# A change to a kernel

A Trainium2 kernel in raw Bass. Each change is traced through the code before it is run; then its result is given, and at the end why.

## The inputs

From the reference program:

~~~python
kernel_name = 'mk_gnn_preln_d2_gnn_r8_460af6'
~~~

The reference program's inputs, by name, type and shape:

~~~text
x: float32 [1250, 512]
src: int32 [21250]
dst: int32 [21250]
node_vec1: float32 [1250, 1]
L0_gnn_f_w1: float32 [64, 16]
L0_gnn_f_b1: float32 [16]
L0_gnn_f_w2: float32 [16, 16]
L0_gnn_f_b2: float32 [16]
L0_gnn_s1_w: float32 [4, 16, 512]
L0_gnn_s1_b: float32 [4, 512]
L0_gnn_b1_w: float32 [4, 16, 512]
L0_gnn_b1_b: float32 [4, 512]
L0_gnn_wq: float32 [4, 512, 512]
L0_gnn_bq: float32 [4, 512]
L0_gnn_wk: float32 [4, 512, 512]
L0_gnn_bk: float32 [4, 512]
L0_gnn_wv: float32 [4, 512, 512]
L0_gnn_bv: float32 [4, 512]
L0_gnn_wo: float32 [4, 512, 512]
L0_gnn_bo: float32 [4, 512]
L0_gnn_s2_w: float32 [4, 16, 512]
L0_gnn_s2_b: float32 [4, 512]
L0_gnn_b2_w: float32 [4, 16, 512]
L0_gnn_b2_b: float32 [4, 512]
L0_gnn_m_w1: float32 [4, 512, 512]
L0_gnn_m_b1: float32 [4, 512]
L0_gnn_m_w2: float32 [4, 512, 512]
L0_gnn_m_b2: float32 [4, 512]
L1_gnn_W1: float32 [512, 512]
L1_gnn_b1: float32 [512]
L1_gnn_W2: float32 [512, 512]
L1_gnn_b2: float32 [512]
~~~

## The kernel

This version passes the check below. Parts that the changes do not touch are left out, as marked.

~~~python
from contextlib import ExitStack
import concourse.bass as bass
from concourse import mybir
ALU = mybir.AluOpType
ACT = mybir.ActivationFunctionType
F32 = mybir.dt.float32
F32R = mybir.dt.float32r
F16 = mybir.dt.float16
BF16 = mybir.dt.bfloat16
I32 = mybir.dt.int32
AX_X = mybir.AxisListType.X
N = 1250
D = 512
E = 21250
L = 4
H = 4
DH = D // H
C = 16
NFREQ = 32
T = 125
NT = N // T
W = 2 * T
NC = NT // 2
KD = D // 128
EC = E // T
QUAD = 4
ECP = EC + QUAD
KC = 96
UNITS = 2 * H
EPS = 1e-5
SCALE = DH ** -0.5
BIG = 1e38
FLOOR = 1e30
MAGIC = 1.5 * 2.0 ** 23
COLS = [(0, 512), (512, 1024), (1024, N)]
PIECES = [(0, 4), (4, 8), (8, NT)]
AHEAD = 2
AHEAD_OF = "sb y yT yTp zC v_e ct ct_t ct_e bst_out bmask bdone ttr Te zt zB zct k_e Tp cnt_out q_st qg wa vt".split()
LOW_ROWS = 112
def build(nc, x, src, dst, node_vec1, f_w1, f_b1, f_w2, f_b2, s1_w, s1_b, b1_w, b1_b, wq, bq, wk, bk, wv, bv,
          wo, bo, s2_w, s2_b, b2_w, b2_b, m_w1, m_b1, m_w2, m_b2, g_W1, g_b1, g_W2, g_b2, out):
    counts_dram = nc.dram_tensor("counts_scratch", [N, N], F32, kind="Internal").ap()
    q_dram = nc.dram_tensor("q_scratch", [NC, 128, KD * W], F32, kind="Internal").ap()
    bias_dram = nc.dram_tensor("edge_bias_scratch", [N, N], F32, kind="Internal").ap()
    with ExitStack() as ctx:
        at = [(nc.sbuf_base + 31) // 32 * 32]
        def place(name, shape, dt, where):
            return nc.alloc_sbuf_tensor_at(name, shape, dt, offset=where)
        def region(nbytes):
            start = at[0]
            at[0] += (nbytes + 31) // 32 * 32
            assert at[0] <= nc.sbuf_usable_end, at[0]
            return start
        def sb(name, shape, dt=F32):
            n = 1
            for k in shape[1:]:
                n *= k
            return place(name, shape, dt, region(n * (2 if dt in (F16, BF16) else 4)))
        def sem(name):
            return ctx.enter_context(nc.semaphore(name))
# ... lines 61 to 63 left out
        V = place("V", [T, 2, NT, D], F32R, r_kv + 2 * 4 * KD * N)
        pbuf = sb("pbuf", [T, 2 * N])
        P = pbuf[:, :].rearrange("p (b n) -> p b n", b=2)
# ... lines 67 to 69 left out
        PT = place("PT", [T, 2, 2, NT, W], F32R, r_pt)
        wa = place("wa", [128, 3, 2, KD, D], F32R, r_pt)
        WV, WK, WQ = (wa[:, i] for i in range(3))
# ... lines 73 to 76 left out
        WO = wm[:, 0]
# ... lines 78 to 108 left out
        deg = sb("deg", [T, NT])
        dis = sb("dis", [T, NT])
        dis0 = sb("dis0", [T, NT])
        dis_a = sb("dis_a", [T, NT])
        dis_b = sb("dis_b", [T, NT])
        def packer(start, end):
            cur = [start]
            def pack(name, shape, dt=F32):
                here = cur[0]
                n = 1
                for k in shape[1:]:
                    n *= k
                cur[0] += (n * (2 if dt in (F16, BF16) else 4) + 31) // 32 * 32
                assert cur[0] <= end + 31, (name, cur[0] - start)
                return place(name, shape, dt, here)
            return pack
        kv_end = r_kv + 2 * 4 * (KD * N + NT * D)
        late = packer(r_kv, kv_end)
        counts = late("counts", [T, NT, N])
# ... lines 128 to 177 left out
        ps = ctx.enter_context(nc.psum_tensor("ps", [128, 8, 512], F32))
# ... lines 179 to 195 left out
        def rows(ap2):
            return ((0, LOW_ROWS), (LOW_ROWS, T))
        def settled(eng):
            eng.sem_inc(s["settled"], 1)
        @block.sync
        def _(sp):
# ... lines 202 to 215 left out
            def load_w(slot, w, name):
                sp.dma_start(slot, w.rearrange("(k p) n -> p k n", p=128)).then_inc(s[name], 16)
            def lay(w, l):
                return w[bass.ds(l, 1)].rearrange("a k n -> (a k) n") if not isinstance(l, int) else w[l]
            def row(b, l):
                return b[bass.ds(l, 1), :] if not isinstance(l, int) else b[l:l + 1, :]
            def load_attn(l, to):
                load_w(to[:, 0], lay(wv, l), "ldA")
                load_w(to[:, 1], lay(wk, l), "ldA")
                load_w(to[:, 2], lay(wq, l), "ldA")
                sp.dma_start(bvb[:, :], row(bv, l).to_broadcast([T, D])).then_inc(s["ldA"], 16)
            def load_ln(l, sw, sbias, bw, bbias):
                for q in (0, 32, 64):
                    sp.dma_start(lnw[q:q + C, 0, :], lay(sw, l)).then_inc(s["ldLN"], 16)
                    sp.dma_start(lnw[q + C:q + C + 1, 0, :], row(sbias, l)).then_inc(s["ldLN"], 16)
                    sp.dma_start(lnw[q:q + C, 1, :], lay(bw, l)).then_inc(s["ldLN"], 16)
                    sp.dma_start(lnw[q + C:q + C + 1, 1, :], row(bbias, l)).then_inc(s["ldLN"], 16)
            def load_o(l):
                load_w(WO, lay(wo, l), "ldO")
                sp.dma_start(bob[:, :], row(bo, l).to_broadcast([T, D])).then_inc(s["ldO"], 16)
            def load_m(l):
                load_w(wm[:, 1], lay(m_w1, l), "ldM")
                load_w(wm[:, 2], lay(m_w2, l), "ldM")
                sp.dma_start(b2b[:, :], row(m_b2, l).to_broadcast([T, D])).then_inc(s["ldM"], 16)
            def load_bias(g, u):
                for a, b in ((0, LOW_ROWS), (LOW_ROWS, T)):
                    start = g * W + u * T + a
                    view = bias_dram[bass.ds(start, b - a), :] if not isinstance(g, int) else bias_dram[start:start + b - a, :]
                    sp.dma_start(bt[a:b, u, :], view).then_inc(s[f"st{u}"], 16)
            def q_view(c):
                return q_dram[c] if isinstance(c, int) else q_dram[bass.ds(c, 1)].rearrange("a p n -> (a p) n")
# ... lines 247 to 249 left out
            load_ln(0, s1_w, s1_b, b1_w, b1_b)
            by_tile = [d.rearrange("(a p) m -> p a m", p=T) for d in (counts_dram, bias_dram)]
            with sp.Fori(0, NT) as t:
                sp.wait_ge(s["ct_e"], AHEAD + 3 * (t + 1))
                sp.dma_start(by_tile[0][:, :, bass.ds(t * T, T)], cblk[:, :, :]).then_inc(s["cnt_out"], 16)
                sp.wait_ge(s["bdone"], AHEAD + t + 1)
                sp.dma_start(by_tile[1][:, :, bass.ds(t * T, T)], blk_bias[:, :, :]).then_inc(s["bst_out"], 16)
# ... lines 257 to 259 left out
            def load_x(c):
                for u in range(2):
                    sp.dma_start(xs[:, u, :], x[(2 * c + u) * T:(2 * c + u + 1) * T, :]).then_inc(s["g_x"], 16)
            def layer(l, last):
                with sp.Fori(0, NC) as c:
                    sp.wait_ge(s["q_e"], KD * (l * NC + c + 1))
                    sp.dma_start(q_view(c), qc_flat).then_inc(s["q_st"], 16)
                sp.wait_ge(s["q_mm"], KD * NC * (l + 1))
                settled(sp)
                for u in range(2):
                    load_bias(0, u)
                sp.wait_ge(s["q_st"], AHEAD + 16 * NC * (l + 1))
                settled(sp)
                sp.dma_start(qc_flat, q_view(0)).then_inc(s["q_ld"], 16)
                sp.wait_ge(s["lnS"], 2 * l + 1)
                settled(sp)
                load_ln(l, s2_w, s2_b, b2_w, b2_b)
                with sp.Fori(0, NC - 1) as g:
                    G = l * NC + g
                    sp.wait_ge(s["qg"], AHEAD + H * (G + 1))
                    sp.dma_start(qc_flat, q_view(g + 1)).then_inc(s["q_ld"], 16)
                    for u in range(2):
                        sp.wait_ge(s["ttr"], AHEAD + (UNITS * G + UNITS - 1 + u))
                        load_bias(g + 1, u)
                sp.wait_ge(s["lnS"], 2 * l + 2)
                settled(sp)
                if not last:
                    load_ln(l + 1, s1_w, s1_b, b1_w, b1_b)
                sp.wait_ge(s["PV"], H * NC * (l + 1))
                settled(sp)
                if not last:
                    load_attn(l + 1, wa_raw)
                else:
                    load_w(wa_raw[:, 0], g_W1, "ldA")
                    sp.dma_start(bvb[:, :], g_b2.rearrange("(a n) -> a n", a=1).to_broadcast([T, D])).then_inc(s["ldA"], 16)
                    load_x(0)
                sp.wait_ge(s["zB"], AHEAD + (2 * NC * (l + 1)))
                settled(sp)
                if not last:
                    load_o(l + 1)
                sp.wait_ge(s["zC"], AHEAD + (2 * NC * (l + 1)))
                if not last:
                    load_m(l + 1)
                else:
                    sp.wait_ge(s["wa"], AHEAD + 3 * L + 1)
                    load_w(W2[:, :, :], g_W2, "ldG")
            with sp.Fori(0, L - 1) as l:
                layer(l, False)
            layer(L - 1, True)
            for c in range(1, NC):
                sp.wait_ge(s["g_xz"], c)
                load_x(c)
            sp.wait_ge(s["cnt_out"], AHEAD + 16 * NT)
            for t in range(NT):
                sp.dma_start(counts[:, t, :], counts_dram[t * T:(t + 1) * T, :]).then_inc(s["g_cnt"], 16)
            for t in range(NT):
                sp.wait_ge(s["g_fz"], t + 1)
                sp.dma_start(out[t * T:(t + 1) * T, :], z[:, t, :]).then_inc(s["g_out"], 16)
            sp.wait_ge(s["g_out"], 16 * NT)
        @block.gpsimd
        def _(pool):
            g = nc.gpsimd
            for name in AHEAD_OF:
                pool.sem_inc(s[name], AHEAD)
            g.memset(ident[:, :], 0.0).then_inc(s["ident"], 1)
            pool.wait_ge(s["ident"], 1)
            g.affine_select(out=ident[:, :], in_=ident[:, :], compare_op=ALU.not_equal, fill=1.0, base=0,
                            pattern=[[-1, 128]], channel_multiplier=1).then_inc(s["ident"], 1)
            g.iota(iota_i[:, :], pattern=[[1, N]], base=0, channel_multiplier=0).then_inc(s["consts"], 1)
            pool.wait_ge(s["consts"], 1)
            g.iota(low_i[:, 0:NT], pattern=[[T, NT]], base=0, channel_multiplier=0).then_inc(s["consts"], 1)
            pool.wait_ge(s["consts"], 2)
            g.iota(low_i[:, NT:NT + 1], pattern=[[0, 1]], base=0, channel_multiplier=1).then_inc(s["consts"], 1)
            pool.wait_ge(s["consts"], 3)
            g.iota(freq_i[0:NFREQ, :], pattern=[[0, 1]], base=1, channel_multiplier=1).then_inc(s["consts"], 1)
            pool.wait_ge(s["consts"], 4)
            g.iota(freq_i[NFREQ:2 * NFREQ, :], pattern=[[0, 1]], base=1, channel_multiplier=1).then_inc(s["consts"], 1)
            pool.wait_ge(s["consts"], 5)
            g.memset(offs[0:NFREQ, :], 0.0).then_inc(s["consts"], 1)
# ... lines 339 to 355 left out
            def split_wa(raw, l, i, loads=64):
                n = 3 * l + i
                pool.wait_ge(s["ldA"], 64 * l + loads)
                settled(pool)
                g.tensor_copy(wa[:, i, 0], raw[:, i]).then_inc(s["wa_hi"], 1)
                pool.wait_ge(s["wa_hi"], n + 1)
                settled(pool)
                g.tensor_tensor(wa[:, i, 1], raw[:, i], wa[:, i, 0].bitcast(F32), ALU.subtract).then_inc(s["wa"], 1)
# ... lines 364 to 367 left out
            def split_ln(i):
                pool.wait_ge(s["ldLN"], 192 * (i + 1))
                pool.wait_ge(s["sb"], AHEAD + NC * i)
                settled(pool)
                g.tensor_copy(lnS[:, :, :], lnw[:, :, :]).then_inc(s["lnhi"], 1)
                pool.wait_ge(s["lnhi"], i + 1)
                settled(pool)
                q = slice(32, 32 + C + 1)
                g.tensor_tensor(lnS[q, :, :], lnw[q, :, :], lnS[q, :, :].bitcast(F32), ALU.subtract).then_inc(s["lnS"], 1)
                pool.wait_ge(s["lnS"], i + 1)
                settled(pool)
            def cond_chunk(f, c):
                pool.wait_ge(s["sb"], AHEAD + f)
                settled(pool)
                g.tensor_copy(condc[:, :], condS[:, bass.ds(c * W, W)].bitcast(F32)).then_inc(s["condc"], 1)
# ... lines 383 to 385 left out
            with pool.Fori(0, NT) as t:
# ... lines 387 to 395 left out
                settled(pool)
                g.tensor_tensor(blk_bias[:, :, :], blk_mask[:, :, :], blk_ln[:, :, :], ALU.add).then_inc(s["bdone"], 1)
            def q_head(G, h):
                pool.wait_ge(s["q_ld"], 16 * (G + 1))
                settled(pool)
                g.tensor_copy(qg[:, 0, h, :], qc[:, h, :]).then_inc(s["qgh"], 1)
                pool.wait_ge(s["qgh"], H * G + h + 1)
                settled(pool)
                g.tensor_tensor(qg[:, 1, h, :], qc[:, h, :], qg[:, 0, h, :].bitcast(F32), ALU.subtract).then_inc(s["qg"], 1)
            def v_split(l, c):
                for u in range(2):
                    i = 2 * (l * NC + c) + u
                    pool.wait_ge(s["vt"], AHEAD + i + 1)
                    settled(pool)
                    vh = V[:, 0, bass.ds(2 * c + u, 1), :].rearrange("p a d -> p (a d)")
                    vl = V[:, 1, bass.ds(2 * c + u, 1), :].rearrange("p a d -> p (a d)")
                    g.tensor_copy(vh, ztmp[:, u, :]).then_inc(s["vhi"], 1)
                    pool.wait_ge(s["vhi"], i + 1)
                    g.tensor_tensor(vl, ztmp[:, u, :], vh.bitcast(F32), ALU.subtract).then_inc(s["v_e"], 1)
            def layer(l, last):
                with pool.Fori(0, NC - 1) as c:
                    cond_chunk(2 * NC * l + c + 1, c + 1)
                    v_split(l, c)
                pool.wait_ge(s["v_mm"], NC * (l + 1))
                settled(pool)
                q_head(l * NC, 0)
                v_split(l, NC - 1)
                for h in range(1, H):
                    q_head(l * NC, h)
                with pool.Fori(0, NC - 1) as g_:
                    G = l * NC + g_
                    for h in range(H):
                        pool.wait_ge(s["S"], UNITS * G + 2 * h + 2)
                        q_head(G + 1, h)
                split_ln(2 * l + 1)
                for c in range(NC):
                    cond_chunk(2 * NC * l + NC + c, c)
                    if c >= 2 and not (last and c > 2):
                        split_wa(wa_raw, l + 1, c - 2, 32 if last else 64)
                if not last:
                    split_ln(2 * l + 2)
                    cond_chunk(2 * NC * (l + 1), 0)
            pool.wait_ge(s["cnt_out"], AHEAD + 16 * NT)
            with pool.Fori(0, L - 1) as l:
                layer(l, False)
# ... lines 441 to 444 left out
        def _(act):
            sc = nc.scalar
            act.wait_ge(s["consts"], 14)
            act.wait_ge(s["emb_f"], 1)
            sc.activation(embT[:, :], phr[:, :], ACT.Sin, scale=6.2831850).then_inc(s["emb"], 1)
            act.wait_ge(s["emb_h"], 3)
            act.wait_ge(s["small_ld"], 16 * 5)
            sc.activation(h1T[:, :], psf[0:C, 0:N], ACT.Silu, bias=fb[:, 0:1]).then_inc(s["h1"], 1)
            sc.preload_act_table_set("natural_log_exp_and_others")
            for i, (a, b) in enumerate(COLS):
                act.wait_ge(s["cond_mm"], 3)
                sc.activation(condT[0:C, a:b], psf[0:C, 2048 + a:2048 + b], ACT.Identity, bias=fb[:, 1:2]).then_inc(s["condT"], 1)
            act.wait_ge(s["i_st"], 2)
            sc.activation(dis_a[:, :], mv_all[:, :, 1], ACT.Ln, bias=eps[:, :]).then_inc(s["i_st"], 1)
            act.wait_ge(s["i_st"], 3)
            sc.activation(dis0[:, :], dis_a[:, :], ACT.Exp, scale=-0.5).then_inc(s["i_st"], 1)
            act.wait_ge(s["i_st"], 9)
            for t in range(NT):
                sc.activation(z[:, t, :], z[:, t, :], ACT.Relu, bias=dis_b[:, t:t + 1], scale=dis[:, t:t + 1]).then_inc(s["z0"], 1)
            with act.Fori(0, NT) as t:
                act.wait_ge(s["ct_mm"], t + 1)
                act.wait_ge(s["ct_t"], AHEAD + 3 * t)
                sc.activation(ct, ps_S, ACT.Copy, accum_out=deg[:, bass.ds(t, 1)]).then_inc(s["ct"], 1)
                act.wait_ge(s["cnt_out"], AHEAD + 16 * t)
                act.wait_ge(s["bmask"], AHEAD + t)
                for p, (a, b) in enumerate(PIECES):
# ... lines 471 to 473 left out
                act.wait_ge(s["bmax"], t + 1)
                sc.activation(blk_ln[:, :, :], blk_max[:, :, :], ACT.Ln).then_inc(s["bln"], 1)
            def rsqrt0(f):
                act.wait_ge(s["stats"], f + 1)
                sc.activation(lnv[:, :], mv[:, :, 1], ACT.Ln, bias=eps[:, :]).then_inc(s["lnv"], 1)
                act.wait_ge(s["lnv"], f + 1)
                sc.activation(r0[:, :], lnv[:, :], ACT.Exp, scale=-0.5).then_inc(s["r0"], 1)
            def yT_out(f):
                for a in range(2):
                    act.wait_ge(s["yTp"], AHEAD + 2 * f + a + 1)
                    sc.activation(yT[:, 0, 2 * a:2 * a + 2].rearrange("p k n -> p (k n)"), ps_yT[:, a, 0:2 * W],
                                  ACT.Copy).then_inc(s["yThi"], 1)
            def q_out(l, c):
                act.wait_ge(s["q_st"], AHEAD + 16 * (l * NC + c))
                act.wait_ge(s["qg"], AHEAD + H * NC * l)
                for j in range(KD):
                    act.wait_ge(s["q_mm"], KD * (l * NC + c) + (j | 1) + 1)
                    sc.activation(qc[:, j, :], ps_q[:, j // 2, (j % 2) * W:(j % 2 + 1) * W], ACT.Identity,
                                  bias=cols[:, bass.ds(l * KD + j, 1)], scale=SCALE).then_inc(s["q_e"], 1)
            def k_out(l, c):
                for j in range(KD):
                    act.wait_ge(s["k_mm"], KD * (l * NC + c) + (j | 1) + 1)
                    sc.activation(kT[:, 0, j, bass.ds(c * W, W)], ps_yT[:, j // 2, (j % 2) * W:(j % 2 + 1) * W], ACT.Identity,
                                  bias=cols[:, bass.ds(l * KD + (L * KD + j), 1)]).then_inc(s["khi"], 1)
            def h_out(l, c):
                for j in range(KD):
                    act.wait_ge(s["h_mm"], KD * (l * NC + c) + (j | 1) + 1)
                    for o, name in ((hT[:, 0, j, :], "hhi"), (qc[:, j, :], "hraw")):
                        sc.activation(o, ps_q[:, j // 2, (j % 2) * W:(j % 2 + 1) * W], ACT.Relu,
                                      bias=cols[:, bass.ds(2 * L * KD + l * KD + j, 1)]).then_inc(s[name], 1)
            def split_m(l):
                act.wait_ge(s["ldM"], 48 * (l + 1))
                act.wait_ge(s["PV"], H * NC * (l + 1))
                for i in range(2):
                    sc.activation(wmS[:, i, 0], wm[:, 1 + i], ACT.Copy).then_inc(s["wm_hi"], 1)
            def exp_unit(U, u):
                act.wait_ge(s["ttr"], AHEAD + U + 1)
                if u is not None:
                    sc.activation(P[:, u, :], P[:, u, :], ACT.Exp, bias=nmx[:, u:u + 1], scale=-1.0,
                                  accum_out=den[:, u:u + 1]).then_inc(s["exp"], 1)
            def turn_out(U, h, u):
                for i, (a, b) in enumerate(PIECES):
                    act.wait_ge(s["Tp"], AHEAD + 3 * U + i + 1)
                    sc.activation(PT[:, h % 2, 0, a:b, u * T:(u + 1) * T],
                                  ps_T[0:T, i, 0:(b - a) * T].rearrange("p (t n) -> p t n", n=T), ACT.Copy).then_inc(s["Thi"], 1)
            def attn_out(G, h):
                act.wait_ge(s["PV"], H * G + h + 1)
                sc.activation(outTg[:, h, :], ps_q[:, h % 2, 0:W], ACT.Copy).then_inc(s["oT"], 1)
            def unit(G, k, last):
                turn_out(UNITS * G + k, k // 2, k % 2)
                if k + 2 < UNITS or not last:
                    exp_unit(UNITS * G + k + 2, k % 2)
            def attn_first(G, before):
                unit(G, 0, False)
                if before:
                    attn_out(G - 1, H - 1)
                unit(G, 1, False)
            def attn_rest(G, last, norm=None):
                for k in range(2, UNITS):
                    unit(G, k, last)
                    if last and k == UNITS - 1:
                        rsqrt0(norm)
                    if k % 2:
                        attn_out(G, k // 2 - 1)
            def layer(l):
                f = 2 * NC * l
                with act.Fori(0, NC - 1) as c:
                    yT_out(f + c)
                    rsqrt0(f + c + 1)
                    q_out(l, c)
                    k_out(l, c)
                yT_out(f + NC - 1)
                q_out(l, NC - 1)
                k_out(l, NC - 1)
                exp_unit(UNITS * NC * l, 0)
                exp_unit(UNITS * NC * l + 1, 1)
                attn_first(l * NC, False)
                with act.Fori(0, NC - 1) as g_:
                    attn_rest(l * NC + g_, False)
                    attn_first(l * NC + g_ + 1, True)
                f2 = 2 * NC * l + NC
                attn_rest(l * NC + NC - 1, True, f2)
                attn_out(l * NC + NC - 1, H - 1)
                split_m(l)
                with act.Fori(0, NC) as c:
                    yT_out(f2 + c)
                    rsqrt0(f2 + c + 1)
                    h_out(l, c)
            rsqrt0(0)
            with act.Fori(0, L) as l:
                layer(l)
            fg = 2 * NC * L
            yT_out(fg)
            act.wait_ge(s["g_dg"], 1)
            sc.activation(dis_a[:, :], dis_b[:, :], ACT.Ln).then_inc(s["g_dg"], 1)
            act.wait_ge(s["g_dg"], 2)
            sc.activation(dis0[:, :], dis_a[:, :], ACT.Exp, scale=-0.5).then_inc(s["g_dg"], 1)
            for c in range(1, NC):
                rsqrt0(fg + c)
                yT_out(fg + c)
            for j in range(KD):
                act.wait_ge(s["g_agd"], j + 1)
                sc.activation(aggT[:, j, :], aggT[:, j, :], ACT.Relu,
                              bias=cols[:, 3 * L * KD + j:3 * L * KD + j + 1]).then_inc(s["g_agT"], 1)
        @block.vector
        def _(dve):
            v = nc.vector
            dve.wait_ge(s["edge_ld"], 16 * 4)
            for i, r in ((0, 128), (1, EC - 128), (2, 128), (3, EC - 128)):
                e = v.tensor_copy(edge_f[0:r, i, :], edge_i[0:r, i, :])
            e.then_inc(s["edge_f"], 1)
            dve.wait_ge(s["consts"], 14)
            v.tensor_copy(low[:, :], low_i[:, :]).then_inc(s["prefix"], 1)
            v.tensor_copy(iota16[:, :], iota_i[:, :])
            v.tensor_scalar(freq[:, :], freq_i[:, :], 1.0 / 16, None, ALU.mult).then_inc(s["prefix"], 1)
            dve.wait_ge(s["prefix"], 2)
            dve.wait_ge(s["small_ld"], 16 * 5)
            v.tensor_scalar(ph[:, :], nb[:, :], freq[:, 0:1], offs[:, 0:1], ALU.mult, ALU.add).then_inc(s["emb_u"], 1)
            dve.wait_ge(s["emb_u"], 1)
            v.tensor_scalar(phr[:, :], ph[:, :], MAGIC, -MAGIC, ALU.add, ALU.add).then_inc(s["emb_r"], 1)
            dve.wait_ge(s["emb_r"], 1)
            v.tensor_tensor(phr[:, :], ph[:, :], phr[:, :], ALU.subtract).then_inc(s["emb_f"], 1)
            dve.wait_ge(s["edge_f"], 1)
            for hf, r in ((0, 128), (1, EC - 128)):
                v.tensor_reduce(mm_[0:r, hf, 0:1], edge_f[0:r, 2 + hf, :], AX_X, ALU.max)
                v.tensor_reduce(mm_[0:r, hf, 1:2], edge_f[0:r, 2 + hf, :], AX_X, ALU.min)
                v.tensor_scalar(mm_[0:r, hf, 4:5], low[0:r, NT:NT + 1], -1.0, float(ECP - 128 * hf), ALU.mult, ALU.add)
                e = v.tensor_scalar(mm_[0:r, hf, 5:6], low[0:r, NT:NT + 1], float(1 + 128 * hf), None, ALU.add)
            e.then_inc(s["rm"], 1)
            dve.wait_ge(s["rm"], 1)
            for hf, r in ((0, 128), (1, EC - 128)):
                v.tensor_scalar(mm_[0:r, hf, 2:3], mm_[0:r, hf, 1:2], float(-T), None, ALU.add)
                e = v.tensor_scalar(rel[0:r, hf, NT:2 * NT], low[0:r, 0:NT], mm_[0:r, hf, 0:1], None, ALU.is_le)
            e.then_inc(s["rel"], 1)
# ... lines 608 to 626 left out
            def tab_step(ins):
                n_tab[0] += 1
                ins.then_inc(s["tab"], 1)
                dve.wait_ge(s["tab"], n_tab[0])
            R = [rtab[:, i * NT:(i + 1) * NT] for i in range(6)]
            tab_step(v.tensor_copy(rtab[:, 0:2 * NT], ps[0:1, 5, 256:256 + 2 * NT]))
            tab_step(v.tensor_tensor(R[3], R[0], R[1], ALU.add))
            tab_step(v.tensor_scalar(R[4], R[3], float(-ECP), 1.0, ALU.add, ALU.max))
            tab_step(v.tensor_scalar(R[2], R[0], -1.0, float(ECP), ALU.mult, ALU.add))
# ... lines 636 to 661 left out
            dve.wait_ge(s["i_st"], 5)
            v.tensor_tensor(dis_b[:, :], dis_a[:, :], dis0[:, :], ALU.mult).then_inc(s["i_st"], 1)
            dve.wait_ge(s["i_st"], 6)
            v.tensor_scalar(dis_a[:, :], dis_b[:, :], -0.5, 1.5, ALU.mult, ALU.add).then_inc(s["i_st"], 1)
            dve.wait_ge(s["i_st"], 7)
            v.tensor_tensor(dis[:, :], dis_a[:, :], dis0[:, :], ALU.mult).then_inc(s["i_st"], 1)
            dve.wait_ge(s["i_st"], 8)
            v.scalar_tensor_tensor(out=dis_b[:, :], in0=mv_all[:, :, 0], scalar=-1.0, in1=dis[:, :], op0=ALU.mult,
# ... lines 670 to 683 left out
            def front_stats(f, c):
                for u in range(2):
                    e = v.bn_stats(stats[:, u, :], tile_of(c, u))
                e.then_inc(s["bn"], 1)
                dve.wait_ge(s["bn"], f + 1)
                settled(dve)
                for u in range(2):
                    e = v.bn_aggr(mv[:, u, :], stats[:, u, :])
                e.then_inc(s["stats"], 1)
            def tile_of(c, u):
                i = 2 * c + u
                return z[:, i, :] if isinstance(i, int) else z[:, bass.ds(i, 1), :].rearrange("p a d -> p (a d)")
            def front_norm(f, c):
# ... lines 697 to 702 left out
                dve.wait_ge(s["nw"], 4 * f + 2)
                v.tensor_scalar(nt_c[:, :], nt_b[:, :], -0.5, 1.5, ALU.mult, ALU.add).then_inc(s["nw"], 1)
                dve.wait_ge(s["nw"], 4 * f + 3)
                v.tensor_tensor(rstd[:, :], nt_c[:, :], r0[:, :], ALU.mult).then_inc(s["nw"], 1)
# ... lines 707 to 710 left out
            def front_mod(f):
                dve.wait_ge(s["sb"], AHEAD + f + 1)
                dve.wait_ge(s["xn"], f + 1)
                dve.wait_ge(s["yTp"], AHEAD + 2 * f)
                for u in range(2):
                    e = v.scalar_tensor_tensor(out=y[:, u, :], in0=ps_sb[:, u, 0, :], scalar=1.0, in1=xn[:, u, :],
                                               op0=ALU.add, op1=ALU.mult)
                e.then_inc(s["ysc"], 1)
                dve.wait_ge(s["ysc"], f + 1)
                for u in range(2):
                    e = v.tensor_tensor(y[:, u, :], y[:, u, :], ps_sb[:, u, 1, :], ALU.add)
                e.then_inc(s["y"], 1)
            def yT_low(f):
                for a in range(2):
                    dve.wait_ge(s["yThi"], 2 * f + a + 1)
                    v.tensor_tensor(yT[:, 1, 2 * a:2 * a + 2].rearrange("p k n -> p (k n)"), ps_yT[:, a, 0:2 * W],
                                    yT[:, 0, 2 * a:2 * a + 2].bitcast(F32).rearrange("p k n -> p (k n)"),
                                    ALU.subtract).then_inc(s["yT"], 1)
            def h_low(l, c):
                for j in range(KD):
                    dve.wait_ge(s["hraw"], KD * (l * NC + c) + j + 1)
                    v.tensor_tensor(hT[:, 1, j, :], qc[:, j, :], hT[:, 0, j, :].bitcast(F32), ALU.subtract).then_inc(s["h_e"], 1)
            def split_m(l, i):
                dve.wait_ge(s["wm_hi"], 2 * l + i + 1)
                v.tensor_tensor(wmS[:, i, 1], wm[:, 1 + i], wmS[:, i, 0].bitcast(F32), ALU.subtract).then_inc(s["wmS"], 1)
            def k_out(l, c):
                for j in range(KD):
                    dve.wait_ge(s["khi"], KD * (l * NC + c) + (j | 1) + 1)
                    v.scalar_tensor_tensor(out=kT[:, 1, j, bass.ds(c * W, W)], in0=ps_yT[:, j // 2, (j % 2) * W:(j % 2 + 1) * W],
                                           scalar=cols[:, bass.ds(l * KD + (L * KD + j), 1)],
                                           in1=kT[:, 0, j, bass.ds(c * W, W)].bitcast(F32), op0=ALU.add,
                                           op1=ALU.subtract).then_inc(s["k_e"], 1)
            def v_out(l, c):
                dve.wait_ge(s["ldA"], 64 * (l + 1))
                dve.wait_ge(s["v_mm"], l * NC + c + 1)
                dve.wait_ge(s["v_e"], AHEAD + 2 * (l * NC + c))
                for u in range(2):
                    v.tensor_tensor(ztmp[:, u, :], ps_q[0:T, u, :], bvb[:, :], ALU.add).then_inc(s["vt"], 1)
            def score_max(G, U, u, first):
                dve.wait_ge(s["S"], U + 1)
                dve.wait_ge(s[f"st{u}"], 32 * (G + 1))
                if not first:
                    dve.wait_ge(s["Tp"], AHEAD + (3 * (U - 1)))
                settled(dve)
                v.tensor_tensor_reduce(out=P[:, u, :], in0=ps_S, in1=bt[:, u, :], scale=-1.0, scalar=FLOOR,
                                       op0=ALU.add, op1=ALU.min, accum_out=nmx[:, u:u + 1]).then_inc(s["ttr"], 1)
            def normalise(U, u):
                dve.wait_ge(s["exp"], U + 1)
                v.tensor_scalar(dmx[:, u:u + 1], den[:, u:u + 1], 1e-30, None, ALU.max).then_inc(s["dmx"], 1)
                dve.wait_ge(s["dmx"], U + 1)
                v.reciprocal(rden[:, u:u + 1], dmx[:, u:u + 1]).then_inc(s["rden"], 1)
                dve.wait_ge(s["rden"], U + 1)
                v.tensor_scalar(P[:, u, :], P[:, u, :], rden[:, u:u + 1], None, ALU.mult).then_inc(s["P"], 1)
            def turn_low(U, h, u):
                for i, (a, b) in enumerate(PIECES):
                    dve.wait_ge(s["Thi"], 3 * U + i + 1)
                    o = PT[:, h % 2, :, a:b, u * T:(u + 1) * T]
                    v.tensor_tensor(o[:, 1], ps_T[0:T, i, 0:(b - a) * T].rearrange("p (t n) -> p t n", n=T),
                                    o[:, 0].bitcast(F32), ALU.subtract).then_inc(s["Te"], 1)
            def attn_add(l, g_):
                dve.wait_ge(s["ldO"], 32 * (l + 1))
                G = l * NC + g_
                for u in range(2):
                    dve.wait_ge(s["wo_mm"], 2 * G + u + 1)
                    v.tensor_tensor(ztmp[:, u, :], ps_q[0:T, u, :], bob[:, :], ALU.add).then_inc(s["zt"], 1)
                for u in range(2):
                    dve.wait_ge(s["zt"], AHEAD + 2 * G + u + 1)
                    v.tensor_tensor(tile_of(g_, u), tile_of(g_, u), ztmp[:, u, :], ALU.add).then_inc(s["zB"], 1)
            def mlp_add(l, c):
                dve.wait_ge(s["ldM"], 48 * (l + 1))
                a = l * NC + c
                for u in range(2):
                    dve.wait_ge(s["o_mm"], 2 * a + u + 1)
                    v.tensor_tensor(ztmp[:, u, :], ps_q[0:T, u, :], b2b[:, :], ALU.add).then_inc(s["zct"], 1)
                    if u == 0:
                        yT_low(2 * NC * l + NC + c + 1)
                for u in range(2):
                    dve.wait_ge(s["zct"], AHEAD + 2 * a + u + 1)
                    v.tensor_tensor(tile_of(c, u), tile_of(c, u), ztmp[:, u, :], ALU.add).then_inc(s["zC"], 1)
            def unit(G, k, last):
                n = k + 2
                if n < UNITS or not last:
                    score_max(G + n // UNITS, UNITS * G + n, n % 2, False)
                turn_low(UNITS * G + k, k // 2, k % 2)
                if n < UNITS or not last:
                    normalise(UNITS * G + n, n % 2)
            def attn_first(l, g_, before):
                for k in range(2):
                    unit(l * NC + g_, k, False)
                if before:
                    attn_add(l, g_ - 1)
            def attn_rest(l, g_, last):
                for k in range(2, UNITS):
                    unit(l * NC + g_, k, last)
            def front_relu(c):
                f = 2 * NC * L + c
                dve.wait_ge(s["g_x"], 32 * (c + 1))
                v.tensor_tensor(z[:, 2 * c:2 * c + 2, :], z[:, 2 * c:2 * c + 2, :], xs[:, :, :], ALU.add).then_inc(s["g_xz"], 1)
                dve.wait_ge(s["g_xz"], c + 1)
                front_stats(f, c)
                front_norm(f, c)
                dve.wait_ge(s["xn"], f + 1)
                dve.wait_ge(s["yTp"], AHEAD + 2 * f)
                v.tensor_scalar(y, xn, 0.0, None, ALU.max).then_inc(s["y"], 1)
            def layer(l, last):
                f = 2 * NC * l
                dve.wait_ge(s["zC"], AHEAD + f)
                settled(dve)
                with dve.Fori(0, NC - 1) as c:
                    front_stats(f + c + 1, c + 1)
                    front_norm(f + c + 1, c + 1)
                    k_out(l, c)
                    front_mod(f + c + 1)
                    v_out(l, c)
                    yT_low(f + c + 1)
                k_out(l, NC - 1)
                v_out(l, NC - 1)
                for u in range(2):
                    score_max(l * NC, UNITS * NC * l + u, u, True)
                for u in range(2):
                    normalise(UNITS * NC * l + u, u)
                attn_first(l, 0, False)
                with dve.Fori(0, NC - 1) as g_:
                    attn_rest(l, g_, False)
                    attn_first(l, g_ + 1, True)
                attn_rest(l, NC - 1, True)
                f2 = 2 * NC * l + NC
                dve.wait_ge(s["zB"], AHEAD + f + 2 * (NC - 1))
                dve.wait_ge(s["Tp"], AHEAD + 3 * UNITS * NC * (l + 1))
                front_stats(f2, 0)
                front_norm(f2, 0)
                front_mod(f2)
                split_m(l, 0)
                attn_add(l, NC - 1)
                yT_low(f2)
                split_m(l, 1)
                dve.wait_ge(s["zB"], AHEAD + f + 2 * NC)
                settled(dve)
                with dve.Fori(0, NC - 1) as c:
                    front_stats(f2 + c + 1, c + 1)
                    front_norm(f2 + c + 1, c + 1)
                    h_low(l, c)
                    front_mod(f2 + c + 1)
                    mlp_add(l, c)
                dve.wait_ge(s["zC"], AHEAD + f + 2 * (NC - 1))
                if last:
                    front_relu(0)
                    h_low(l, NC - 1)
                else:
                    front_stats(f2 + NC, 0)
                    front_norm(f2 + NC, 0)
                    h_low(l, NC - 1)
                    front_mod(f2 + NC)
                mlp_add(l, NC - 1)
            dve.wait_ge(s["z0"], NT)
            dve.wait_ge(s["ct_t"], AHEAD + 3 * NT)
            front_stats(0, 0)
            front_norm(0, 0)
            front_mod(0)
            yT_low(0)
            with dve.Fori(0, L - 1) as l:
                layer(l, False)
            layer(L - 1, True)
            v.tensor_scalar(dis_b[:, :], deg[:, :], 1.0, None, ALU.add).then_inc(s["g_dg"], 1)
            dve.wait_ge(s["g_dg"], 3)
            v.tensor_tensor(dis_a[:, :], dis_b[:, :], dis0[:, :], ALU.mult).then_inc(s["g_dg"], 1)
            dve.wait_ge(s["g_dg"], 4)
            v.tensor_tensor(dis_a[:, :], dis_a[:, :], dis0[:, :], ALU.mult).then_inc(s["g_dg"], 1)
            dve.wait_ge(s["g_dg"], 5)
            v.tensor_scalar(dis_b[:, :], dis_a[:, :], -0.5, 1.5, ALU.mult, ALU.add).then_inc(s["g_dg"], 1)
            dve.wait_ge(s["g_dg"], 6)
            v.tensor_tensor(dis[:, :], dis_b[:, :], dis0[:, :], ALU.mult).then_inc(s["g_dg"], 1)
            dve.wait_ge(s["g_dg"], 7)
            fg = 2 * NC * L
            dve.wait_ge(s["zC"], AHEAD + fg)
            for c in range(NC):
                if c + 1 < NC:
                    front_relu(c + 1)
                for u in range(2):
                    dve.wait_ge(s["g_hs_mm"], 2 * c + u + 1)
                    v.tensor_scalar(hs[:, 2 * c + u, :], ps_q[0:T, u, :], dis[:, 2 * c + u:2 * c + u + 1], None,
                                    ALU.mult).then_inc(s["g_hs"], 1)
                if c + 1 < NC:
                    yT_low(fg + c + 1)
            dve.wait_ge(s["wa"], AHEAD + 3 * L + 1)
            for t in range(NT):
                e = v.tensor_scalar(diags[:, t * T:(t + 1) * T], ident[0:T, 0:T], dis[:, t:t + 1], None, ALU.mult)
            e.then_inc(s["g_diag"], 1)
            dve.wait_ge(s["g_cnt"], 16 * NT)
            for t in range(NT):
                e = v.tensor_tensor(counts[:, t, t * T:(t + 1) * T], counts[:, t, t * T:(t + 1) * T], ident[0:T, 0:T], ALU.add)
            e.then_inc(s["g_A"], 1)
            dve.wait_ge(s["g_bc"], 1)
            v.tensor_copy(disb[:, :], psf[:, 0:N]).then_inc(s["g_disb"], 1)
            dve.wait_ge(s["g_disb"], 1)
            for j in range(KD):
                dve.wait_ge(s["g_ag"], j + 1)
                o = 1536 * (j % 2)
                v.tensor_tensor(aggT[:, j, :], psf[:, o:o + N], disb[:, :], ALU.mult).then_inc(s["g_agd"], 1)
            for t in range(NT):
                dve.wait_ge(s["g_hs_mm"], NT + t + 1)
                v.tensor_scalar(hs[:, t, :], ps_q[0:T, t % 2, :], dis[:, t:t + 1], None, ALU.mult).then_inc(s["g_hs"], 1)
            for t in range(NT):
                dve.wait_ge(s["g_ft"], t + 1)
                v.scalar_tensor_tensor(out=ztmp[:, t % 2, :], in0=ps[0:T, t % 2, :], scalar=dis[:, t:t + 1], in1=bvb[:, :],
                                       op0=ALU.mult, op1=ALU.add).then_inc(s["g_fin"], 1)
                dve.wait_ge(s["g_fin"], t + 1)
                v.tensor_tensor(z[:, t, :], z[:, t, :], ztmp[:, t % 2, :], ALU.add).then_inc(s["g_fz"], 1)
        @block.tensor
        def _(pe):
# ... lines 921 to 939 left out
            for a, b in COLS:
                mm(psf[0:C, a:b], fw1[:, :], embT[:, a:b], start=True, stop=True).then_inc(s["emb_h"], 1)
            pe.wait_ge(s["h1"], 1)
            pe.wait_ge(s["cols"], 1)
            pe.wait_ge(s["tabi"], 1)
            pe.wait_ge(s["edgeT"], 1)
            for a, b in COLS:
                mm(psf[0:C, 2048 + a:2048 + b], fw2[:, :], h1T[:, a:b], start=True, stop=True).then_inc(s["cond_mm"], 1)
            pe.wait_ge(s["consts"], 14)
            pe.wait_ge(s["condT"], 3)
            mm(ps[0:T, 7, :], zeros16[:, 0:T], zeros16[:, :], start=True, stop=True).then_inc(s["oh_used"], QUAD)
            with pe.Fori(0, NT) as t:
                quads = pe.value_load(tab[0:1, bass.ds(t + NT, 1)], min_val=1, max_val=EC // QUAD + 1)
# ... lines 953 to 973 left out
            def product(out_, lhs, rhs, start, stop):
                for i, (a, b) in enumerate(((0, 0), (0, 1), (1, 0))):
                    e = mm(out_, lhs(a), rhs(b), start=start and i == 0, stop=stop and i == 2)
                return e
            def scale_bias(f, i):
                pe.wait_ge(s["condc"], f + 1)
                pe.wait_ge(s["lnS"], i + 1)
                pe.wait_ge(s["y"], AHEAD + f)
                for u in range(2):
                    for a in range(2):
                        e = mm(ps_sb[:, u, a, :], condc[:, u * T:(u + 1) * T], lnS[:, a, :], start=True, stop=True)
                e.then_inc(s["sb"], 1)
            def turn_y(f, k_e=None):
                pe.wait_ge(s["y"], AHEAD + f + 1)
                pe.wait_ge(s["yT"], AHEAD + 2 * f)
                if k_e is not None:
                    pe.wait_ge(s["k_e"], AHEAD + k_e)
                for k in range(KD):
                    for u in range(2):
                        o = (k % 2) * W + u * T
                        e = turn(ps_yT[:, k // 2, o:o + T], y[:, u, k * 128:(k + 1) * 128], ident[0:T, 0:T])
                    if k % 2:
                        e.then_inc(s["yTp"], 1)
            def features(out_banks, w, rhs, name, f=None, free=None):
                for j in range(KD):
                    if free is not None and j % 2 == 0:
                        pe.wait_ge(s[free[0]], AHEAD + free[1] - 1 + j // 2)
                    for k in range(KD):
                        if f is not None and j == 0 and k % 2 == 0:
                            pe.wait_ge(s["yT"], AHEAD + 2 * f + k // 2 + 1)
                        e = product(out_banks[:, j // 2, (j % 2) * W:(j % 2 + 1) * W], lambda i: w[:, i, k, j * 128:(j + 1) * 128],
                                    lambda i: rhs[:, i, k, :], k == 0, k == KD - 1)
                    e.then_inc(s[name], 1)
            def nodes(u, lhs, w, blocks=None):
                for k in range(KD):
                    if blocks is not None:
                        pe.wait_ge(s["h_e"], blocks + k + 1)
                    e = product(ps_q[0:T, u, :], lambda i: lhs[:, i, k, u * T:(u + 1) * T], lambda i: w[:, i, k, :],
                                k == 0, k == KD - 1)
                return e
# ... lines 1014 to 1026 left out
            def mlp(l, c, next_norm):
                a, f = l * NC + c, 2 * NC * l + NC + c
                pe.wait_ge(s["wmS"], 2 * l + 1)
                features(ps_q, wmS[:, 0], yT, "h_mm", f, ("zct", 2 * a))
                if next_norm is not None:
                    scale_bias(f + 1, next_norm)
                pe.wait_ge(s["hraw"], KD * a + 2)
                pe.wait_ge(s["wmS"], 2 * l + 2)
                nodes(0, hT, wmS[:, 1], KD * a).then_inc(s["o_mm"], 1)
                turn_y(f + 1)
                pe.wait_ge(s["hraw"], KD * (a + 1))
                nodes(1, hT, wmS[:, 1]).then_inc(s["o_mm"], 1)
            def scores(G, U, h, u):
                pe.wait_ge(s["qg"], AHEAD + (H * G + h + 1))
                pe.wait_ge(s["ttr"], AHEAD + U)
                for a, b in COLS:
                    e = product(psf[0:T, a:b], lambda i: qg[:, i, h, u * T:(u + 1) * T], lambda i: kT[:, i, h, a:b], True, True)
                e.then_inc(s["S"], 1)
            def turn_probs(U, u):
                pe.wait_ge(s["P"], U + 1)
                pe.wait_ge(s["Te"], AHEAD + 3 * U)
                for p, (a, b) in enumerate(PIECES):
                    for m in range(a, b):
                        e = turn(ps_T[0:T, p, (m - a) * T:(m - a + 1) * T], P[:, u, m * T:(m + 1) * T], ident[0:T, 0:T])
                    e.then_inc(s["Tp"], 1)
            def attend(G, h, part):
# ... lines 1053 to 1062 left out
                if part != 0:
                    e.then_inc(s["PV"], 1)
            def unit(G, k, last):
                n = k + 2
                if n < UNITS or not last:
                    scores(G + n // UNITS, UNITS * G + n, n % UNITS // 2, n % 2)
                turn_probs(UNITS * G + k, k % 2)
            def attn_first(G, before):
                for k in range(2):
                    unit(G, k, False)
                    if before and k == 0:
                        attend(G - 1, H - 1, 2)
                    elif before:
                        attn_project(G - 1)
            def attn_rest(G, last):
                for k in range(2, UNITS):
                    unit(G, k, last)
                    attend(G, k // 2 - 1, k % 2)
            def attn_project(G):
                pe.wait_ge(s["oT"], H * (G + 1))
                for u in range(2):
                    for k in range(KD):
                        e = mm(ps_q[0:T, u, :], outTg[:, k, u * T:(u + 1) * T], WO[:, k, :], start=(k == 0), stop=(k == KD - 1))
                    e.then_inc(s["wo_mm"], 1)
            def layer(l, last):
                pe.wait_ge(s["zct"], AHEAD + 2 * NC * l)
                settled(pe)
                with pe.Fori(0, NC - 1) as c:
                    project(l, c, True)
                project(l, NC - 1, False)
                pe.wait_ge(s["k_e"], AHEAD + KD * NC * (l + 1))
                for u in range(2):
                    scores(l * NC, UNITS * NC * l + u, 0, u)
                pe.wait_ge(s["v_e"], AHEAD + 2 * NC * (l + 1))
                settled(pe)
                attn_first(l * NC, False)
                pe.wait_ge(s["ldO"], 32 * (l + 1))
                settled(pe)
                with pe.Fori(0, NC - 1) as g_:
                    attn_rest(l * NC + g_, False)
                    attn_first(l * NC + g_ + 1, True)
                attn_rest(l * NC + NC - 1, True)
                pe.wait_ge(s["ttr"], AHEAD + UNITS * NC * (l + 1))
                pe.wait_ge(s["Te"], AHEAD + 3 * UNITS * NC * (l + 1))
                scale_bias(2 * NC * l + NC, 2 * l + 1)
                attend(l * NC + NC - 1, H - 1, 2)
                attn_project(l * NC + NC - 1)
                turn_y(2 * NC * l + NC)
                pe.wait_ge(s["zt"], AHEAD + 2 * NC * (l + 1))
                settled(pe)
                with pe.Fori(0, NC - 1) as c:
                    mlp(l, c, 2 * l + 1)
                mlp(l, NC - 1, None if last else 2 * l + 2)
# ... lines 1116 to 1124 left out
            for c in range(NC):
                pe.wait_ge(s["yT"], AHEAD + 2 * (fg + c + 1))
                pe.wait_ge(s["g_hs"], 2 * c)
                for u in range(2):
# ... lines 1129 to 1163 left out
_P = "L0_gnn_"
_INS = ["x", "src", "dst", "node_vec1"] + [_P + n for n in (
    "f_w1 f_b1 f_w2 f_b2 s1_w s1_b b1_w b1_b wq bq wk bk wv bv wo bo s2_w s2_b b2_w b2_b m_w1 m_b1 m_w2 m_b2").split()] + [
    "L1_gnn_W1", "L1_gnn_b1", "L1_gnn_W2", "L1_gnn_b2"]
def kernel(**inputs):
# ... lines 1169 to 1174 left out
    for name in _INS:
        a = _np.ascontiguousarray(inputs[name])
        arrays[f"in_{name}_dram"] = a
        args.append(nc.dram_tensor(f"in_{name}_dram", a.shape, _mybir.dt.from_np(a.dtype), kind="ExternalInput").ap())
    args.append(nc.dram_tensor("out_0_dram", (N, D), F32, kind="ExternalOutput").ap())
# ... lines 1180 to 1183 left out
~~~

## The check

Each version is built for the chip and then run in the instruction-level simulator with its race detector on. The run must end, and the outputs must be finite and agree with the reference within bounds. A version can fail by a data race, a semaphore race, a deadlock, NaN or inf, wrong values, a read of memory that it has not written, or a refusal by the build. The simulator fills memory that was never written with NaN and refuses most reads of bytes that still belong to an earlier tile.

## Change 1, to the kernel above

~~~diff
--- before.py
+++ after.py
@@ -306,12 +306,16 @@
             with sp.Fori(0, L - 1) as l:
                 layer(l, False)
             layer(L - 1, True)
+            sp.wait_ge(s["cnt_out"], AHEAD + 16 * NT)
+            loaded = 0
             for c in range(1, NC):
                 sp.wait_ge(s["g_xz"], c)
                 load_x(c)
-            sp.wait_ge(s["cnt_out"], AHEAD + 16 * NT)
-            for t in range(NT):
-                sp.dma_start(counts[:, t, :], counts_dram[t * T:(t + 1) * T, :]).then_inc(s["g_cnt"], 16)
+                if c == 1:
+                    sp.wait_ge(s["o_mm"], 2 * NC * L)
+                while loaded < min(NT, 3 * c):
+                    sp.dma_start(counts[:, loaded, :], counts_dram[loaded * T:(loaded + 1) * T, :]).then_inc(s["g_cnt"], 16)
+                    loaded += 1
             for t in range(NT):
                 sp.wait_ge(s["g_fz"], t + 1)
                 sp.dma_start(out[t * T:(t + 1) * T, :], z[:, t, :]).then_inc(s["g_out"], 16)
@@ -560,14 +564,15 @@
                     rsqrt0(f2 + c + 1)
                     h_out(l, c)
             rsqrt0(0)
-            with act.Fori(0, L) as l:
+            with act.Fori(0, L - 1) as l:
                 layer(l)
-            fg = 2 * NC * L
-            yT_out(fg)
             act.wait_ge(s["g_dg"], 1)
             sc.activation(dis_a[:, :], dis_b[:, :], ACT.Ln).then_inc(s["g_dg"], 1)
             act.wait_ge(s["g_dg"], 2)
             sc.activation(dis0[:, :], dis_a[:, :], ACT.Exp, scale=-0.5).then_inc(s["g_dg"], 1)
+            layer(L - 1)
+            fg = 2 * NC * L
+            yT_out(fg)
             for c in range(1, NC):
                 rsqrt0(fg + c)
                 yT_out(fg + c)
@@ -870,7 +875,6 @@
             yT_low(0)
             with dve.Fori(0, L - 1) as l:
                 layer(l, False)
-            layer(L - 1, True)
             v.tensor_scalar(dis_b[:, :], deg[:, :], 1.0, None, ALU.add).then_inc(s["g_dg"], 1)
             dve.wait_ge(s["g_dg"], 3)
             v.tensor_tensor(dis_a[:, :], dis_b[:, :], dis0[:, :], ALU.mult).then_inc(s["g_dg"], 1)
@@ -881,6 +885,7 @@
             dve.wait_ge(s["g_dg"], 6)
             v.tensor_tensor(dis[:, :], dis_b[:, :], dis0[:, :], ALU.mult).then_inc(s["g_dg"], 1)
             dve.wait_ge(s["g_dg"], 7)
+            layer(L - 1, True)
             fg = 2 * NC * L
             dve.wait_ge(s["zC"], AHEAD + fg)
             for c in range(NC):
~~~

### Trace

1. The diff, in its order.
   - SP tail: the `cnt_out` wait moves ahead of the `load_x` loop. The ten `counts` loads spread over c = 1..4, with a new wait on `o_mm`. Touches `counts` (at r_kv), `xs`, `g_cnt`.
   - ACT: the loop runs L-1 = 3 layers. The two `g_dg` activations follow it, then `layer(L - 1)`, then `yT_out(fg)`. Touches `dis_a`, `dis0`, `g_dg`, `yThi`.
   - DVE, first hunk: `layer(L - 1, True)` leaves its place before the degree chain.
   - DVE, second hunk: it returns after the wait for `g_dg` 7.

2. SP count. NC = 5, NT = 10. `while loaded < min(NT, 3 * c)` gives 3, 6, 9, 10 loads at c = 1, 2, 3, 4. All ten are issued, so `g_cnt` reaches 160 and `dve.wait_ge(s["g_cnt"], 16 * NT)` can be met.

3. SP overlay. `counts` takes 10*1250*4 = 50000 bytes from r_kv. The region starts with 40000 bytes ahead of `V`, so `counts` also covers about 10000 bytes of `V`. Can PE still be reading there? The last layer on SP already waits `PV`, then `zC` at AHEAD + 40, and `wa` at AHEAD + 3*L + 1. The final `zC` comes from `mlp_add`, which waits `o_mm` up to 40. The new `sp.wait_ge(s["o_mm"], 2 * NC * L)` asks for 40 as well, with 2 increments per `mlp` call over 20 calls. If `wa_raw` or `wmS` lies there, the `wa` wait covers Pool's split reads and `o_mm` covers PE's. The placements are left out, but the waits cover these readers.

4. SP order against DVE. Does the `o_mm` wait hold up an `xs` load? `load_x(c)` comes before it in the same iteration, and `o_mm` 40 depends on nothing later on SP. That closes it.

5. Degree chain operands. `deg`, `dis`, `dis0`, `dis_a` and `dis_b` have their own `sb` slots. DVE has waited `z0` at NT, after ACT's last read of `dis_b` and `dis` in the first phase. The printed layer code, both ACT and DVE, writes none of these five; `front_norm` is partly left out. The chain's own order is DVE 1, ACT 2 and 3, DVE 4 to 7, each behind a wait. The values are sound if the chain is reached.

6. Is it reached? ACT now executes `act.wait_ge(s["g_dg"], 1)` after layers 0, 1, 2 and before anything of layer 3. DVE gives `g_dg` 1 only after its own layers 0, 1, 2. So DVE must finish layer 2 using only what ACT gives in its layers 0..2.

7. ACT's supply through layer 2. In `layer(l)`, `yT_out` runs for f = 10l .. 10l+4 and again for f2 = 10l+5 .. 10l+9. Layer 0 covers 0..9, layer 1 covers 10..19, layer 2 covers 20..29. Each call gives two increments of `yThi`, so the total is 60. `yThi` is not in `AHEAD_OF`, so it has no head start. `rsqrt0` runs one step ahead: with c = 4 it calls `rsqrt0(f2 + c + 1)` = `rsqrt0(30)`. `h_out(2, 4)` also runs.

8. DVE's demand at the end of layer 2. l = 2, f2 = 25. After the loop, `front_stats(30, 0)` and `front_norm(30, 0)` need `r0` 31, which `rsqrt0(30)` supplies. `h_low(2, 4)` needs `hraw` up to 60, which `h_out(2, 4)` supplies. `front_mod(30)` needs `sb` from PE's `scale_bias(f + 1, next_norm)`, which is supplied too. Next is `mlp_add(l, NC - 1)`.

9. Inside `mlp_add(2, 4)`, with u = 0, the code runs `yT_low(2 * NC * l + NC + c + 1)` = 20 + 5 + 4 + 1 = 30. `yT_low(30)` executes `dve.wait_ge(s["yThi"], 2 * f + a + 1)`, which is 61 for a = 0 and 62 for a = 1. Step 7 gave 60. Who makes 61? Only ACT's `yT_out(30)`, the first call of `layer(3)`, since f = 2*NC*3 = 30. In ACT's queue it stands behind the `g_dg` wait.

10. The cycle: ACT waits for `g_dg` 1. DVE gives it by `v.tensor_scalar(dis_b[:, :], deg[:, :], ...)`, which follows `mlp_add(2, 4)`. DVE waits for `yThi` 61, which ACT gives only past its wait. Could DVE pass its own wait? The Trainium skill describes ScalarE and VectorE queues as strict FIFO, so neither side skips ahead. PE's `turn_y(30)` can raise `yTp` for ACT, but this does not free ACT from `g_dg`.

11. The old order confirms the dependence. There ACT ran all four layers and then `yT_out(fg)` = `yT_out(40)` before waiting `g_dg`, so the matching `yT_low(40)` inside DVE's last `mlp_add` was served. The new text keeps `yT_out(fg)` after layer 3 but leaves `yT_out(30)` behind the moved wait.

12. Remaining place: `layer(L - 1)` on ACT with a plain integer. Its indices go through `bass.ds` with integers and `act.Fori(0, NC - 1)`, the same form DVE uses for its last layer. Nothing illegal appears in the operands.

13. Weighing: the SP changes close on `zC`, `wa` and `o_mm`. The ACT/DVE cycle is certain on every schedule and arises at the end of layer index 2, before the spread `counts` loads start. The forecast is that the run stops there, with ACT at `g_dg` >= 1 and DVE at `yThi` >= 61, and the other engines starved behind them.

Verdict before the run: it deadlocks (chance of passing: 2 in 100).

### Result

The version deadlocked.

~~~text
DeadlockException: Deadlock detected!
simulate(): machine quiescent with 12 timeline(s) still parked — deadlock:
  Core 0: DVE waits for ACT, ACT waits for DVE.
  The program has branches, so an instruction said to be still to come may never run.
  Core 0: DVE is stuck at I-3796 (TensorTensor, kernel.py:731): yThi (Sem196) is 60 and must be >= 61. ACT I-1968 (Activation, kernel.py:488) would add 1, but comes 5 instructions after I-1953, where ACT is stuck; 15 more instructions would add to it.
  Core 0: ACT is stuck at I-1953 (Activation, kernel.py:570): g_dg (Sem209) is 0 and must be >= 1. DVE I-3807 (TensorScalarPtr, kernel.py:878) would add 1, but comes 7 instructions after I-3796, where DVE is stuck; 6 more instructions would add to it.
  Core 0: PE is stuck at I-6551 (EventSemaphore, just after kernel.py:981): zct (Sem203) is 31 and must be >= 32. DVE I-36
~~~

## Trying a fix

Steps 9 and 10 found it: DVE I-3796 holds `yThi` at 60 short of 61, ACT I-1953 `g_dg` at 0 short of 1. PE's `zct` 31 follows; the message is cut there. A repair must supply `g_dg` 1 without `yT_out(30)`; `deg` is ready before the layers.

~~~diff
--- before.py
+++ after.py
@@ -874,7 +874,7 @@
             front_mod(0)
             yT_low(0)
+            v.tensor_scalar(dis_b[:, :], deg[:, :], 1.0, None, ALU.add).then_inc(s["g_dg"], 1)
             with dve.Fori(0, L - 1) as l:
                 layer(l, False)
-            v.tensor_scalar(dis_b[:, :], deg[:, :], 1.0, None, ALU.add).then_inc(s["g_dg"], 1)
             dve.wait_ge(s["g_dg"], 3)
             v.tensor_tensor(dis_a[:, :], dis_b[:, :], dis0[:, :], ALU.mult).then_inc(s["g_dg"], 1)
~~~

`g_dg` reaches 1 before any layer, so ACT passes its wait after layer 2, runs both activations and reaches `yT_out(30)`. DVE then passes `yThi` 61 and finds `g_dg` at 3. `z0` and `yThi` order the early write of `dis_b` behind ACT. Remaining risks are left-out uses of `dis_b` and the hidden overlay under the early `counts` loads; `o_mm` 40 likely covers the latter. Chance of passing: 85 in 100.

The patched version passed the check.

The pass confirms that the first `g_dg` increment was what ACT lacked; the patched version was not run on a chip. The patch cures the cycle: one add moves ahead of the layers, no wait is added, and the two activations and the rest of the chain stay ahead of the last layer. The forecast's `o_mm` remark guesses at left-out placements; the pass shows no conflict there, but no run tested the SP hunk alone. The try's "must" is too strict: ACT's wait could also be placed behind `yT_out(30)`, which would let DVE reach the add.

## Why change 1 failed

An engine must not wait for a token that another engine gives only after using an item which the first engine still has queued behind that wait. The rule comes from the code's waits and from the strict FIFO queues that the Trainium skill gives for VectorE and ScalarE, so a chip would hang too (not run). Before the change, `yT_out(fg)` stood ahead of ACT's wait.

The trace in hindsight. The forecast was right. Step 9 decided it with the count of step 7, and step 10 closes the cycle; these three hold. Step 3 rests on left-out placements of `wa_raw` and `wmS`, and step 8 on the partly left-out `front_norm` for its need of `r0`. The new `o_mm` wait is already met when SP reaches it: SP has by then passed `zC` at `AHEAD + 40`, whose last increment follows DVE's wait for `o_mm` 40. The failing run stops before the spread `counts` loads; the patched version keeps them and the integer call of ACT's last layer, so its pass settles both as far as the check goes.

To carry over. When a cross-engine chain is moved between layers of a software-pipelined kernel, check whether the other engine's previous layer already waits for the next layer's first item. Compare the last wait value it needs with the increments issued ahead of the moved wait.
